# A change to a kernel

A Trainium2 kernel in raw Bass. Each change is traced through the code before it is run; then its result is given, and at the end why.

## The inputs

From the reference program:

~~~python
kernel_name = 'mk_seq_preln_d1_jaxref_r8_9b32d2'
_drawn_inputs = setup_inputs
def setup_inputs(seed: int=0):
    np.random.seed(seed)
    _w = jnp.asarray
    def _L0_attn_setup():
        import jax, jax.numpy as jnp
        import numpy as np
        B, S, E = (2, 256, 256)
        H, KVH, D = (32, 8, 64)
        ROPE_THETA = 10000.0
        def apply_rope(t, pos):
            d = t.shape[-1]
            half = d // 2
            inv_freq = 1.0 / ROPE_THETA ** (jnp.arange(half, dtype=jnp.float32) / half)
            ang = pos[:, None].astype(jnp.float32) * inv_freq[None, :]
            cos = jnp.cos(ang)[None, None]
            sin = jnp.sin(ang)[None, None]
            t1, t2 = (t[..., :half], t[..., half:])
            return jnp.concatenate([t1 * cos - t2 * sin, t1 * sin + t2 * cos], axis=-1).astype(t.dtype)
        key = jax.random.key(seed)
        ks = jax.random.split(key, 5)
        sc = 1.0 / np.sqrt(E)
        return {'x': jax.random.normal(ks[0], (B, S, E), jnp.float32), 'Wq': jax.random.normal(ks[1], (E, H * D), jnp.float32) * sc, 'Wk': jax.random.normal(ks[2], (E, KVH * D), jnp.float32) * sc, 'Wv': jax.random.normal(ks[3], (E, KVH * D), jnp.float32) * sc, 'Wo': jax.random.normal(ks[4], (H * D, E), jnp.float32) * sc}
    _L0_attn_in = _L0_attn_setup()
    def _L0_ffn_setup():
        import jax, jax.numpy as jnp
        import numpy as np
        EPS = 1e-07
        def per_token_quant_int8(x, eps=EPS):
            absmax = jnp.max(jnp.abs(x), axis=-1, keepdims=True)
            scale = jnp.maximum(absmax, eps) / 127.0
            q = jnp.clip(jnp.round(x / scale), -128, 127).astype(jnp.int8)
            return (q, scale)
        key = jax.random.key(seed)
        k1, k2, k3, k4 = jax.random.split(key, 4)
        B, S, IN, OUT = (4, 512, 256, 256)
        x = jax.random.normal(k1, (B, S, IN), dtype=jnp.float32)
        weight = jax.random.randint(k2, (OUT, IN), -127, 128, dtype=jnp.int32).astype(jnp.int8)
        w_scale = jax.random.uniform(k3, (OUT, 1), dtype=jnp.float32) * 0.01 + 0.0001
        bias = jax.random.normal(k4, (OUT,), dtype=jnp.float32)
        return {'x': x, 'weight': weight, 'w_scale': w_scale, 'bias': bias}
    _L0_ffn_in = _L0_ffn_setup()
    _d = {'L0_attn_x': _L0_attn_in['x'], 'L0_attn_Wq': _L0_attn_in['Wq'], 'L0_attn_Wk': _L0_attn_in['Wk'], 'L0_attn_Wv': _L0_attn_in['Wv'], 'L0_attn_Wo': _L0_attn_in['Wo'], 'L0_ffn_weight': _L0_ffn_in['weight'], 'L0_ffn_w_scale': _L0_ffn_in['w_scale'], 'L0_ffn_bias': _L0_ffn_in['bias']}
    _x0 = _d['L0_attn_x']
    _d['L0_attn_x'] = jax.random.normal(jax.random.fold_in(jax.random.key(seed), 1), (4, 512, 256), dtype=_x0.dtype)
    del _x0
    return _d
def setup_inputs(seed=0):
    import zlib
    import numpy as np
    out = dict(_drawn_inputs(seed))
    spreads = {}
    factors = {}
    for name, (base, spread) in spreads.items():
        noise = np.random.default_rng([zlib.crc32(name.encode()), seed]).standard_normal(out[name].shape)
        drawn = base * np.exp(spread * noise) if base else spread * noise
        out[name] = jnp.asarray(drawn.astype(out[name].dtype))
    for name, factor in factors.items():
        out[name] = (out[name] * factor).astype(out[name].dtype)
    return out
~~~

## The kernel

This version passes the check below. Parts that the changes do not touch are left out, as marked.

~~~python
import numpy as np
import concourse.bass as bass
from concourse import mybir
from contextlib import ExitStack
BATCH, SEQ, EMB = 4, 512, 256
HEADS, KV_HEADS, HEAD_DIM = 32, 8, 64
GROUP_HEADS = HEADS // KV_HEADS
LN_EPS, QUANT_EPS, QUANT_MAX = 1e-5, 1e-7, 127.0
P = 128
TOK_TILES = BATCH * SEQ // P
Q_TILES = SEQ // P
K_TILES = EMB // P
STEPS = BATCH * KV_HEADS
UNITS = Q_TILES * GROUP_HEADS
PROJ_TILES = 3
# ... lines 16 to 28 stand in the diff
                         ffn_weight: bass.AP, ffn_scale: bass.AP, ffn_bias: bass.AP,
                         cos_table: bass.AP, sin_table: bass.AP, out: bass.AP):
    f32, f32r, bf16, f16 = mybir.dt.float32, mybir.dt.float32r, mybir.dt.bfloat16, mybir.dt.float16
# ... lines 32 to 35 left out
    with ctx:
        def sb(name, shape, dt):
            return ctx.enter_context(nc.sbuf_tensor(name, shape, dt))
        def pb(name):
            return ctx.enter_context(nc.psum_tensor(name, [P, 512], f32))
        def sem(name):
            return ctx.enter_context(nc.semaphore(name))
        ident = sb("ident", [P, P], f32)
# ... lines 44 to 67 stand in the diff
        o_norm = sb("o_norm", [P, GROUP_HEADS * HEAD_DIM], f32)
        oT = sb("oT", [P, 2, 2 * P], f32r)
        stats = sb("stats", [P, TOK_TILES, 6], f32)
        mean_var = sb("mean_var", [P, TOK_TILES, 2], f32)
# ... lines 72 to 76 left out
        fw_raw = sb("fw_raw", [P, K_TILES, EMB // 4], mybir.dt.int32)
        fw_b = sb("fw_b", [P, K_TILES, EMB], bf16)
        fwT = sb("fwT", [P, K_TILES, EMB], bf16)
        fscale = sb("fscale", [P, EMB], f32)
# ... lines 81 to 101 stand in the diff
        wv_hi, wv_lo, wo_hi, wo_lo = sem("wv_hi"), sem("wv_lo"), sem("wo_hi"), sem("wo_lo")
# ... lines 103 to 115 stand in the diff
        amax_done, quant_step, q_ready, q_turned = sem("amax_done"), sem("quant_step"), sem("q_ready"), sem("q_turned")
        qT_kept, ffn_done, ffn_step, out_ready, stored = sem("qT_kept"), sem("ffn_done"), sem("ffn_step"), sem("out_ready"), sem("stored")
        block = ctx.enter_context(nc.Block())
        LAST = STEPS // 2 - 1
        def all_steps(eng, body):
# ... lines 121 to 125 left out
            body(LAST, 0, False, False)
            body(LAST, 1, False, True)
# ... lines 128 to 157 stand in the diff
                for q in range(4):
                    o = q ^ 1
                    sp.dma_start(swp[ring][32 * q:32 * q + 32, :], raw[ring][32 * o:32 * o + 32, :])\
                        .then_inc(swapped[ring], 16)
            def place_queries(it, par, j):
                T, _, _ = tile_no(it, par, j)
# ... lines 164 to 185 left out
        def _(pool):
            def load_group_weights(it, par):
# ... lines 188 to 190 left out
                nc.gpsimd.dma_start(wg_raw[par][:, :, :],
                             w_group[bass.ds(g, 1), :, :].rearrange("o (k p) n -> p (o k) n", p=P))\
                    .then_inc(wg_loaded[par], 16)
            def load_values(it, par):
# ... lines 195 to 208 stand in the diff
            nc.gpsimd.memset(zero[:, :], 0.0).then_inc(const_zeroed, 1)
            pool.wait_ge(const_zeroed, 4)
            for m in (ident, ident_b):
                nc.gpsimd.affine_select(out=m[:, :], in_=m[:, :], compare_op=ALU.not_equal, fill=1.0, base=0,
                                        pattern=[[-1, P]], channel_multiplier=1).then_inc(const_ready, 1)
            nc.gpsimd.affine_select(out=mask[:, :], in_=mask[:, :], compare_op=ALU.is_ge, fill=MASKED, base=0,
                                    pattern=[[-1, P]], channel_multiplier=1).then_inc(const_ready, 1)
            def split_group_weights(it, par):
# ... lines 217 to 220 left out
                nc.gpsimd.tensor_tensor(wg[par][:, HI, :, :], wg_raw[par][:, :, :],
                                        zero[:, :].unsqueeze(2).broadcast_to([P, K_TILES, GROUP_COLS]),
                                        ALU.add).then_inc(wg_hi, 1)
                pool.wait_ge(wg_hi, t + 1)
                nc.gpsimd.tensor_tensor(wg[par][:, LO, :, :], wg_raw[par][:, :, :],
# ... lines 226 to 238 stand in the diff
                if more:
# ... lines 240 to 245 stand in the diff
        @block.tensor
        def _(pe):
            def turn_xn(t):
# ... lines 249 to 251 left out
                for k in range(K_TILES):
                    last = nc.tensor.transpose(s_bank[t % 4][:, k * P:(k + 1) * P],
                                               xn[t % 2][:, k * P:(k + 1) * P], ident[:, :])
                last.then_inc(xn_turned, 1)
            def split_product(out_ap, left, right, n):
                for k in range(n):
                    for a, b in ((HI, HI), (HI, LO), (LO, HI)):
                        last = nc.tensor.matmul(out_ap, left(a, k), right(b, k),
                                                start=(k == 0 and (a, b) == (HI, HI)),
                                                stop=(k == n - 1 and (a, b) == (LO, HI)))
                return last
            def values(t):
                pe.wait_ge(xT_lo, t + 1)
# ... lines 265 to 275 stand in the diff
                    turn_xn(t + 1)
                values(t)
            pe.wait_ge(fw_cast, 1)
            for n in range(K_TILES):
                for k in range(K_TILES):
                    last = nc.tensor.transpose(o_bank[:, :].bitcast(bf16)[:, k * EMB + n * P:k * EMB + (n + 1) * P],
                                               fw_b[:, n, k * P:(k + 1) * P], ident_b[:, :])
            last.then_inc(fw_turned, 1)
            def project(it, par, j):
                b = (it * 2 + par) // KV_HEADS
                cols = slice(j * P, (j + 1) * P)
                if j == 0:
                    pe.wait_ge(wg_lo, it * 2 + (par + 1))
                split_product(x_bank[:, :],
                              lambda a, k: wg[par][:, a, k, cols],
                              lambda c, k: xT[:, c, k, bass.ds(b * SEQ, SEQ)], K_TILES).then_inc(proj_done, 1)
# ... lines 292 to 304 left out
                    .then_inc(scores_done, 1)
            def turn(it, par, u):
# ... lines 307 to 337 stand in the diff
            for j in range(PROJ_TILES):
                if j >= 1:
                    pe.wait_ge(raw_kept, j)
                project(0, 0, j)
            pe.wait_ge(xT_lo, TOK_TILES)
            for u in range(LAG):
                scores(0, 0, u)
            def step(it, par, first, last):
                nit, npar = following(it, par)
                T = it * 6 + (3 * par + 3)
                J = part_no(it, par, 0)
                for u in range(UNITS):
                    if u + LAG < UNITS:
                        scores(it, par, u + LAG)
# ... lines 352 to 403 stand in the diff
                pe.wait_ge(q_ready, t + 1)
                if t >= 2:
                    pe.wait_ge(qT_kept, t - 1)
                for k in range(K_TILES):
                    last = nc.tensor.transpose(t_bank[t % 2][:, :].bitcast(bf16)[:, k * P:(k + 1) * P],
                                               qi[t % 2][:, k * P:(k + 1) * P], ident_b[:, :])
                last.then_inc(q_turned, 1)
            def ffn_product(t):
# ... lines 412 to 414 left out
                for k in range(K_TILES):
                    last = nc.tensor.matmul(s_bank[t % 4][:, 0:EMB], qiT[t % 2][:, k, :], fwT[:, k, :],
# ... lines 417 to 420 left out
            for t in range(TOK_TILES):
                if t + 1 < TOK_TILES:
                    turn_quant(t + 1)
                ffn_product(t)
# ... lines 425 to 432 stand in the diff
            root(1)
            for t in range(TOK_TILES):
                act.wait_ge(xn_turned, t + 1)
                nc.scalar.activation(xT[:, HI, :, t * P:(t + 1) * P],
# ... lines 437 to 454 stand in the diff
                T, ring, _ = tile_no(it, par, j)
                act.wait_ge(rope_done, T + 1)
                if not (isinstance(it, int) and it == 0):
                    act.wait_ge(scores_done, unit_no(it, par, -UNITS))
                if j == 1:
# ... lines 460 to 466 stand in the diff
                slot = par * UNITS + u
                act.wait_ge(max_done, U + 1)
                if not (isinstance(U, int) and U < 2):
                    act.wait_ge(turned, U - 1)
                nc.scalar.activation(prob[u % 2][:, 0:n], s_bank[slot % 4][:, 0:n], ACT.Exp,
# ... lines 472 to 489 stand in the diff
                    keep_high(0, 0, j - 1)
            keep_high(0, 0, 2)
            act.wait_ge(wo_lo, WO_CHUNKS)
            for u in range(LAG - 1):
                exponentials(0, 0, u)
            def step(it, par, first, last):
                nit, npar = following(it, par)
                for u in range(UNITS):
                    keep_probT(it, par, u)
                    if u + LAG - 1 < UNITS:
# ... lines 500 to 513 stand in the diff
            for t in range(TOK_TILES):
                act.wait_ge(q_turned, t + 1)
# ... lines 516 to 520 left out
        def _(dve):
# ... lines 522 to 535 left out
            def statistics(n):
# ... lines 537 to 540 left out
                for t in range(TOK_TILES):
                    dve.wait_ge(stats_done, n * TOK_TILES + TOK_TILES)
# ... lines 543 to 549 stand in the diff
                nc.vector.tensor_scalar(xn[t % 2][:, :], resid[:, t, :], mean_var[:, t, 0:1], rstd[:, t:t + 1],
                                        ALU.subtract, ALU.mult).then_inc(xn_ready, 1)
# ... lines 552 to 557 left out
            for t in range(TOK_TILES):
                dve.wait_ge(xT_hi, t + 1)
                cols = slice(t * P, (t + 1) * P)
                nc.vector.tensor_tensor(xT[:, LO, :, cols],
                                        s_bank[t % 4][:, 0:EMB].rearrange("p (k n) -> p k n", k=K_TILES),
# ... lines 563 to 582 stand in the diff
                dve.wait_ge(scores_done, U + 1)
                nc.vector.tensor_reduce(neg_max[:, slot:slot + 1], s_bank[slot][:, 0:n], AX.X, ALU.max,
                                        negate=True).then_inc(max_done, 1)
            def normalise_output(it, par, v):
                J = part_no(it, par, v)
                at = par * UNITS + v * GROUP_HEADS
                dve.wait_ge(pv_done, J * GROUP_HEADS + GROUP_HEADS)
                if not (isinstance(J, int) and J == 0):
                    dve.wait_ge(o_normed, J)
                nc.vector.reciprocal(row_inv[:, :], row_sum[:, at:at + GROUP_HEADS]).then_inc(inv_done, 1)
                dve.wait_ge(inv_done, J + 1)
# ... lines 594 to 602 stand in the diff
                nc.vector.tensor_tensor(oT[:, LO, :], x_bank[:, 0:EMB], oT[:, HI, :].bitcast(f32),
                                        ALU.subtract).then_inc(oT_lo, 1)
            def add_product(it, par, v):
                J = part_no(it, par, v)
                b = (it * 2 + par) // KV_HEADS
                dve.wait_ge(wo_done, J + 1)
                if not (isinstance(J, int) and J == 0):
                    dve.wait_ge(resid_added, J)
# ... lines 611 to 645 stand in the diff
            dve.wait_ge(resid_added, STEPS * Q_TILES)
            statistics(1)
            for t in range(TOK_TILES):
                nc.vector.tensor_scalar(xn_all[:, t, :], resid[:, t, :], mean_var[:, t, 0:1], rstd[:, t:t + 1],
                                        ALU.subtract, ALU.mult).then_inc(xn_ready, 1)
# ... lines 651 to 655 left out
            nc.vector.tensor_scalar(in_scale[:, :], in_scale[:, :], QUANT_EPS, 1.0 / QUANT_MAX,
                                    ALU.max, ALU.mult).then_inc(quant_step, 1)
            dve.wait_ge(quant_step, 1)
            nc.vector.reciprocal(in_inv[:, :], in_scale[:, :]).then_inc(quant_step, 1)
            dve.wait_ge(quant_step, 2)
            def quantise(t):
# ... lines 662 to 688 stand in the diff
            quantise(1)
            for t in range(TOK_TILES):
                if t + 2 < TOK_TILES:
# ... lines 692 to 722 left out
~~~

## The check

Each version is built for the chip and then run in the instruction-level simulator with its race detector on. The run must end, and the outputs must be finite and agree with the reference within bounds. A version can fail by a data race, a semaphore race, a deadlock, NaN or inf, wrong values, a read of memory that it has not written, or a refusal by the build. The simulator fills memory that was never written with NaN and refuses most reads of bytes that still belong to an earlier tile.

## Change 1, to the kernel above

~~~diff
--- before.py
+++ after.py
@@ -16,13 +16,19 @@
 KEYS = 2
 GROUP_COLS = (GROUP_HEADS + 2) * HEAD_DIM
 LAG = 3
-PROJECT_AT = {0: 0, 2: 1, 4: 2}
-ROTATE_AT = {2: 0, 5: 1, 8: 2}
-HIGH_AT = {3: 0, 6: 1, 9: 2}
-LOW_AT = {4: 0, 7: 1, 10: 2}
+ATTEND_LAG = 2
+PROJECT_AT = {0: 0, 1: 1, 4: 2}
+ROTATE_AT = {3: 0, 4: 1, 7: 2}
+HIGH_AT = {5: 0, 7: 1, 10: 2}
+LOW_AT = {6: 0, 8: 1, 11: 2}
 MASKED = -3.0e38
+PROB_SCALE = 2.0 ** 14
+VALUE_SCALE = 2.0 ** 10
+EXPONENT_BITS = 0x7F800000
+LEAST_SUM = 1e-30
 ROUND_MAGIC = 1.5 * 2.0 ** 23
 HI, LO = 0, 1
+WO_STAGES = 6
 WO_CHUNKS = HEADS * HEAD_DIM // (2 * P)
 LN_STEPS = 5
 def attention_ffn_kernel(nc: bass.Bass, x: bass.AP, w_group: bass.AP, w_value: bass.AP, w_out: bass.AP,
@@ -44,24 +50,25 @@
         ident_b = sb("ident_b", [P, P], bf16)
         mask = sb("mask", [P, P], bf16)
         zero = sb("zero", [P, 1], f32)
+        ones = sb("ones", [P, P], f32)
+        pow_rows = sb("pow_rows", [P, KV_HEADS], f32)
         cos = sb("cos", [P, SEQ], f32)
         sin = sb("sin", [P, SEQ], f32)
         resid = sb("resid", [P, TOK_TILES, EMB], f32)
         xT = sb("xT", [P, 2, K_TILES, TOK_TILES * P], f32r)
-        value = sb("value", [P, TOK_TILES, KV_HEADS * HEAD_DIM], f32)
+        value = sb("value", [P, 2, TOK_TILES, KV_HEADS * HEAD_DIM], f16)
         wo = sb("wo", [P, 2, HEADS * HEAD_DIM // P, EMB], f32r)
         wv = sb("wv", [P, 2, K_TILES, KV_HEADS * HEAD_DIM], f32r)
         wg_raw = [sb(f"wg_raw{n}", [P, K_TILES, GROUP_COLS], f32) for n in range(2)]
         wg = [sb(f"wg{n}", [P, 2, K_TILES, GROUP_COLS], f32r) for n in range(2)]
-        vg = [sb(f"vg{n}", [P, Q_TILES, HEAD_DIM], f32) for n in range(2)]
+        vg = [sb(f"vg{n}", [P, 2, Q_TILES, HEAD_DIM], f16) for n in range(2)]
         qT = [sb(f"qT{n}", [P, GROUP_HEADS, SEQ], f32r) for n in range(2)]
         kT = [sb(f"kT{n}", [P, 2, SEQ], f32r) for n in range(2)]
-        raw = [sb(f"raw{n}", [P, SEQ], f32) for n in range(2)]
-        swp = [sb(f"swp{n}", [P, SEQ], f32) for n in range(2)]
-        q_hi = sb("q_hi", [P, SEQ], f32r)
-        q_lo = sb("q_lo", [P, SEQ], f32r)
+        raw = [sb(f"raw{n}", [P, SEQ], f32)[:, :] for n in range(PROJ_TILES)]
+        swp = [sb(f"swp{n}", [P, SEQ], f32)[:, :] for n in range(PROJ_TILES)]
+        q_hi, q_lo = wv[:, HI, 0, :], wv[:, HI, 1, :]
         prob = [sb(f"prob{n}", [P, SEQ], f32) for n in range(2)]
-        probT = [sb(f"probT{n}", [P, SEQ], f32) for n in range(2)]
+        probT = [sb(f"probT{n}", [P, 2, SEQ], f16) for n in range(4)]
         neg_max = sb("neg_max", [P, 4], f32)
         row_sum = sb("row_sum", [P, UNITS * 2], f32)
         row_inv = sb("row_inv", [P, GROUP_HEADS], f32)
@@ -81,21 +88,21 @@
         fbias = sb("fbias", [P, EMB], f32)
         in_scale = sb("in_scale", [P, TOK_TILES], f32)
         in_inv = sb("in_inv", [P, TOK_TILES], f32)
-        qa = sb("qa", [P, EMB], f32)
-        qb = sb("qb", [P, EMB], f32)
         qi = [sb(f"qi{n}", [P, EMB], bf16) for n in range(2)]
         qiT = [sb(f"qiT{n}", [P, K_TILES, P], bf16) for n in range(2)]
-        scaled = sb("scaled", [P, EMB], f32)
         ffn16 = sb("ffn16", [P, EMB], f16)
-        wo_stage = [ap[:, :].rearrange("p (t n) -> p t n", n=EMB) for ap in (*prob, *probT)]
-        xn_all = value[:, 0:TOK_TILES // 2, :].rearrange("p t (u n) -> p (t u) n", n=EMB)
+        wo_stage = [prob[0][:, :], prob[1][:, :]] + [probT[n][:, :, :].rearrange("p a n -> p (a n)").bitcast(f32)
+                                                     for n in range(4)]
+        wv_abs, wv_pow, wv_inv = swp, swp[0], swp[1]
+        qa, qb, scaled = raw[0][:, 0:EMB], raw[1][:, 0:EMB], swp[0][:, 0:EMB]
+        xn_all = value[:, 0, :, :].bitcast(f32)
         s_bank = [pb(f"s_bank{n}") for n in range(4)]
         t_bank = [pb(f"t_bank{n}") for n in range(2)]
         o_bank = pb("o_bank")
         x_bank = pb("x_bank")
         const_zeroed, const_ready = sem("const_zeroed"), sem("const_ready")
         x_loaded, wv_loaded = sem("x_loaded"), sem("wv_loaded")
-        wo_loaded = [sem(f"wo_loaded{n}") for n in range(4)]
+        wo_loaded = [sem(f"wo_loaded{n}") for n in range(WO_STAGES)]
         tables_loaded, ffn_loaded = sem("tables_loaded"), sem("ffn_loaded")
         wg_loaded = [sem(f"wg_loaded{n}") for n in range(2)]
         vg_loaded = [sem(f"vg_loaded{n}") for n in range(2)]
@@ -103,13 +110,14 @@
         wg_hi, wg_lo = sem("wg_hi"), sem("wg_lo")
         stats_done, aggr_done, ln_step, root_done = sem("stats_done"), sem("aggr_done"), sem("ln_step"), sem("root_done")
         xn_ready, xn_turned, xT_hi, xT_lo = sem("xn_ready"), sem("xn_turned"), sem("xT_hi"), sem("xT_lo")
-        v_done, v_kept = sem("v_done"), sem("v_kept")
+        v_done, v_hi, v_lo = sem("v_done"), sem("v_hi"), sem("v_lo")
+        wv_step, wv_summed, pow_spread, pow_kept = sem("wv_step"), sem("wv_summed"), sem("pow_spread"), sem("pow_kept")
         proj_done, raw_kept = sem("proj_done"), sem("raw_kept")
-        swapped = [sem(f"swapped{n}") for n in range(2)]
-        rope_part, rope_done, hi_kept, lo_kept = sem("rope_part"), sem("rope_done"), sem("hi_kept"), sem("lo_kept")
+        swapped = [sem(f"swapped{n}") for n in range(PROJ_TILES)]
+        rope_first, rope_second, rope_done, hi_kept, lo_kept = sem("rope_first"), sem("rope_second"), sem("rope_done"), sem("hi_kept"), sem("lo_kept")
         q_placed = [sem(f"q_placed{n}") for n in range(2)]
         scores_done, max_done, exp_done = sem("scores_done"), sem("max_done"), sem("exp_done")
-        turned, probT_kept, pv_done = sem("turned"), sem("probT_kept"), sem("pv_done")
+        turned, probT_hi, probT_lo, pv_done = sem("turned"), sem("probT_hi"), sem("probT_lo"), sem("pv_done")
         inv_done, o_normed, o_turned = sem("inv_done"), sem("o_normed"), sem("o_turned")
         oT_hi, oT_lo, wo_done, resid_added = sem("oT_hi"), sem("oT_lo"), sem("wo_done"), sem("resid_added")
         fw_cast, fw_turned, fwT_kept = sem("fw_cast"), sem("fw_turned"), sem("fwT_kept")
@@ -128,30 +136,35 @@
         def following(it, par):
             return (it, 1) if par == 0 else (it + 1, 0)
         def tile_no(it, par, j):
-            return it * 6 + (3 * par + j), (3 * par + j) % 2, it * 3 + (3 * par + j) // 2
+            return it * (2 * PROJ_TILES) + (PROJ_TILES * par + j), j, it * 2 + par
         def unit_no(it, par, u):
             return it * (2 * UNITS) + (par * UNITS + u)
         def part_no(it, par, v):
             return it * (2 * Q_TILES) + (par * Q_TILES + v)
+        def query_part(it, par, v):
+            if v >= 0:
+                return it, par, v
+            return (it - 1, 1, v + Q_TILES) if par == 0 else (it, 0, v + Q_TILES)
         def query_tile(v):
             return Q_TILES - 1 - v
         @block.sync
         def _(sp):
+            for k in range(K_TILES):
+                sp.dma_start(raw[k][:, :], w_value[k * P:(k + 1) * P, :]).then_inc(wv_loaded, 16)
             for b in range(BATCH):
                 sp.dma_start(resid[:, b * Q_TILES:(b + 1) * Q_TILES, :],
                              x_tiles[:, b * Q_TILES:(b + 1) * Q_TILES, :]).then_inc(x_loaded, 16)
-            for k in range(K_TILES):
-                sp.dma_start(raw[k][:, :], w_value[k * P:(k + 1) * P, :]).then_inc(wv_loaded, 16)
             sp.dma_start(cos[:, :], cos_table).then_inc(tables_loaded, 16)
             sp.dma_start(sin[:, :], sin_table).then_inc(tables_loaded, 16)
-            for c in range(WO_CHUNKS):
-                if c >= 4:
-                    sp.wait_ge(wo_lo, c - 3)
-                sp.dma_start(wo_stage[c % 4], w_out[c * 2 * P:(c + 1) * 2 * P, :].rearrange("(t p) n -> p t n", p=P))\
-                    .then_inc(wo_loaded[c % 4], 16)
             sp.dma_start(fw_raw[:, :, :], ffn_weight.rearrange("(t p) k -> p t k", p=P)).then_inc(ffn_loaded, 16)
             sp.dma_start(fscale[:, :], ffn_scale.rearrange("n o -> o n").partition_broadcast(P)).then_inc(ffn_loaded, 16)
             sp.dma_start(fbias[:, :], ffn_bias.rearrange("(o n) -> o n", o=1).partition_broadcast(P)).then_inc(ffn_loaded, 16)
+            for c in range(WO_CHUNKS):
+                if c >= WO_STAGES:
+                    sp.wait_ge(wo_lo, c - WO_STAGES + 1)
+                sp.dma_start(wo_stage[c % WO_STAGES].rearrange("p (t n) -> p t n", n=EMB),
+                             w_out[c * 2 * P:(c + 1) * 2 * P, :].rearrange("(t p) n -> p t n", p=P))\
+                    .then_inc(wo_loaded[c % WO_STAGES], 16)
             def swap_halves(it, par, j):
                 T, ring, _ = tile_no(it, par, j)
                 sp.wait_ge(raw_kept, T + 1)
@@ -195,14 +208,16 @@
                 s = it * 2 + par
                 b, g = s // KV_HEADS, s % KV_HEADS
                 if isinstance(s, int) and s == 0:
-                    pool.wait_ge(v_kept, TOK_TILES)
+                    pool.wait_ge(v_lo, TOK_TILES)
                 if not (isinstance(it, int) and it == 0):
                     pool.wait_ge(pv_done, unit_no(it, par, -UNITS))
-                nc.gpsimd.dma_start(vg[par][:, :, :],
-                             value[:, bass.ds(b * Q_TILES, Q_TILES), bass.ds(g * HEAD_DIM, HEAD_DIM)])\
-                    .then_inc(vg_loaded[par], 16)
+                for a in (HI, LO):
+                    nc.gpsimd.dma_start(vg[par][:, a, :, :], value[:, a, bass.ds(b * Q_TILES, Q_TILES),
+                                                                   bass.ds(g * HEAD_DIM, HEAD_DIM)])\
+                        .then_inc(vg_loaded[par], 16)
             for par in range(2):
                 load_group_weights(0, par)
+            nc.gpsimd.memset(ones[:, :], 1.0).then_inc(const_ready, 1)
             nc.gpsimd.memset(ident[:, :], 0.0).then_inc(const_zeroed, 1)
             nc.gpsimd.memset(ident_b[:, :], 0.0).then_inc(const_zeroed, 1)
             nc.gpsimd.memset(mask[:, :], 0.0).then_inc(const_zeroed, 1)
@@ -226,13 +241,16 @@
                                         wg[par][:, HI, :, :].bitcast(f32), ALU.subtract).then_inc(wg_lo, 1)
             for par in range(2):
                 split_group_weights(0, par)
-            for c in range(WO_CHUNKS):
-                pool.wait_ge(wo_loaded[c % 4], 16 * (c // 4) + 16)
-                rows = slice(2 * c, 2 * c + 2)
-                nc.gpsimd.tensor_copy(wo[:, HI, rows, :], wo_stage[c % 4]).then_inc(wo_hi, 1)
-                pool.wait_ge(wo_hi, c + 1)
-                nc.gpsimd.tensor_tensor(wo[:, LO, rows, :], wo_stage[c % 4],
-                                        wo[:, HI, rows, :].bitcast(f32), ALU.subtract).then_inc(wo_lo, 1)
+            def rotate_second(it, par, j):
+                T, ring, use = tile_no(it, par, j)
+                pool.wait_ge(swapped[ring], use * 64 + 64)
+                nc.gpsimd.tensor_tensor(swp[ring][:, :], swp[ring][:, :], sin[:, :], ALU.mult).then_inc(rope_second, 1)
+                pool.wait_ge(rope_second, T + 1)
+                pool.wait_ge(rope_first, T + 1)
+                nc.gpsimd.tensor_tensor(raw[ring][:, :], raw[ring][:, :], swp[ring][:, :], ALU.add).then_inc(rope_done, 1)
+            pool.wait_ge(tables_loaded, 32)
+            for j in range(PROJ_TILES):
+                rotate_second(0, 0, j)
             load_values(0, 0)
             def step(it, par, first, last):
                 more = not (isinstance(it, int) and it == LAST)
@@ -240,6 +258,8 @@
                     load_group_weights(it + 1, par)
                 if not last:
                     load_values(*following(it, par))
+                    for j in range(PROJ_TILES):
+                        rotate_second(*following(it, par), j)
                 if more:
                     split_group_weights(it + 1, par)
             all_steps(pool, step)
@@ -265,11 +285,22 @@
                 if t == 0:
                     pe.wait_ge(wv_lo, K_TILES)
                 if t >= 2:
-                    pe.wait_ge(v_kept, t - 1)
+                    pe.wait_ge(v_lo, t - 1)
                 split_product(t_bank[t % 2][:, :],
                               lambda a, k: xT[:, a, k, t * P:(t + 1) * P],
                               lambda b, k: wv[:, b, k, :], K_TILES).then_inc(v_done, 1)
-            pe.wait_ge(const_ready, 3)
+            pe.wait_ge(const_ready, 4)
+            pe.wait_ge(wv_step, K_TILES)
+            for k in range(K_TILES):
+                last = nc.tensor.matmul(o_bank[:, :], ones[:, :], wv_abs[k][:, :], start=(k == 0), stop=(k == K_TILES - 1))
+            last.then_inc(wv_summed, 1)
+            pe.wait_ge(wv_step, K_TILES + 2)
+            for g in range(KV_HEADS):
+                for a in range(2):
+                    last = nc.tensor.matmul(x_bank[HEAD_DIM * a:HEAD_DIM * (a + 1), g:g + 1],
+                                            wv_pow[:, g * HEAD_DIM:(g + 1) * HEAD_DIM], ident[:, 0:1],
+                                            start=True, stop=True)
+            last.then_inc(pow_spread, 1)
             turn_xn(0)
             for t in range(TOK_TILES):
                 if t + 1 < TOK_TILES:
@@ -307,31 +338,36 @@
                 i, U, ring = query_tile(u // GROUP_HEADS), unit_no(it, par, u), u % 2
                 pe.wait_ge(exp_done, U + 1)
                 if not (isinstance(U, int) and U < 2):
-                    pe.wait_ge(probT_kept, U - 1)
+                    pe.wait_ge(probT_lo, U - 1)
                 for k in range(i + 1):
                     last = nc.tensor.transpose(t_bank[ring][:, k * P:(k + 1) * P],
                                                prob[ring][:, k * P:(k + 1) * P], ident[:, :])
                 last.then_inc(turned, 1)
             def attend(it, par, u):
-                i, h, U, ring = query_tile(u // GROUP_HEADS), u % GROUP_HEADS, unit_no(it, par, u), u % 2
-                pe.wait_ge(probT_kept, U + 1)
+                h, U, ring, i = u % GROUP_HEADS, unit_no(it, par, u), u % 4, query_tile(u // GROUP_HEADS)
+                pe.wait_ge(probT_lo, U + 1)
                 if u == 0:
-                    pe.wait_ge(vg_loaded[par], it * 16 + 16)
+                    pe.wait_ge(vg_loaded[par], it * 32 + 32)
                 if h == 0 and not (isinstance(U, int) and U == 0):
                     pe.wait_ge(o_normed, part_no(it, par, u // GROUP_HEADS))
                 for k in range(i + 1):
-                    last = nc.tensor.matmul(o_bank[:, h * HEAD_DIM:(h + 1) * HEAD_DIM],
-                                            probT[ring][:, k * P:(k + 1) * P], vg[par][:, k, :],
-                                            start=(k == 0), stop=(k == i))
+                    for a, b in ((HI, HI), (HI, LO), (LO, HI)):
+                        last = nc.tensor.matmul(o_bank[:, h * HEAD_DIM:(h + 1) * HEAD_DIM],
+                                                probT[ring][:, a, k * P:(k + 1) * P], vg[par][:, b, k, :],
+                                                start=(k == 0 and (a, b) == (HI, HI)),
+                                                stop=(k == i and (a, b) == (LO, HI)))
                 last.then_inc(pv_done, 1)
             def turn_output(it, par, v):
-                pe.wait_ge(o_normed, part_no(it, par, v) + 1)
+                J = part_no(it, par, v)
+                pe.wait_ge(o_normed, J + 1)
+                if not (isinstance(J, int) and J == 0):
+                    pe.wait_ge(resid_added, J)
                 for a in range(2):
                     last = nc.tensor.transpose(x_bank[:, a * P:(a + 1) * P], o_norm[:, a * P:(a + 1) * P], ident[:, :])
                 last.then_inc(o_turned, 1)
             def out_product(it, par, v):
-                g = (it * 2 + par) % KV_HEADS
-                pe.wait_ge(oT_lo, part_no(it, par, v) + 1)
+                g, J = (it * 2 + par) % KV_HEADS, part_no(it, par, v)
+                pe.wait_ge(oT_lo, J + 1)
                 split_product(x_bank[:, EMB:2 * EMB],
                               lambda a, k: oT[:, a, k * P:(k + 1) * P],
                               lambda c, k: wo[:, c, g * 2 + k, :], 2).then_inc(wo_done, 1)
@@ -352,52 +388,30 @@
                     elif not last:
                         scores(nit, npar, u + LAG - UNITS)
                     turn(it, par, u)
-                    if u >= 1:
-                        attend(it, par, u - 1)
+                    if u >= ATTEND_LAG:
+                        attend(it, par, u - ATTEND_LAG)
                     elif not first:
-                        attend(it - 1 if par == 0 else it, 1 - par, UNITS - 1)
-                    if u == 0 and not last:
-                        if first:
-                            pe.wait_ge(raw_kept, T)
+                        attend(it - 1 if par == 0 else it, 1 - par, UNITS + u - ATTEND_LAG)
+                    if u in PROJECT_AT and not last:
+                        j = PROJECT_AT[u]
+                        if j == 1 or first:
+                            pe.wait_ge(raw_kept, T + j)
                         else:
-                            pe.wait_ge(resid_added, J - 1)
-                        project(nit, npar, 0)
-                    if u == 1 and not first:
-                        if last:
-                            pe.wait_ge(resid_added, J - 1)
-                        else:
-                            pe.wait_ge(raw_kept, T + 1)
-                        turn_output(it - 1 if par == 0 else it, 1 - par, Q_TILES - 1)
-                    if u == 2 and not last:
-                        if first:
-                            pe.wait_ge(raw_kept, T + 1)
-                        else:
-                            pe.wait_ge(oT_lo, J)
-                        project(nit, npar, 1)
-                    if u == 3 and not first:
-                        if not last:
+                            pe.wait_ge(resid_added, J - 1 if j == 0 else J)
+                        project(nit, npar, j)
+                    if u % 4 == 2 and not (first and u == 2):
+                        if u == 2 and not last:
                             pe.wait_ge(raw_kept, T + 2)
-                        out_product(it - 1 if par == 0 else it, 1 - par, Q_TILES - 1)
-                    if u == 4 and not last:
-                        if first:
-                            pe.wait_ge(raw_kept, T + 2)
-                        else:
-                            pe.wait_ge(resid_added, J)
-                        project(nit, npar, 2)
-                    if u % 4 == 1 and u > 4:
-                        i = u // 4 - 1
-                        if i == 0 and not last:
+                        if u == 6 and not last:
                             pe.wait_ge(raw_kept, T + 3)
-                        else:
-                            pe.wait_ge(resid_added, J + i)
-                        turn_output(it, par, i)
-                    if u % 4 == 3 and u > 4:
+                        turn_output(*query_part(it, par, u // 4 - 1))
+                    if u % 4 == 3 and not (first and u == 3):
                         if first and u == 7:
                             pe.wait_ge(wo_lo, WO_CHUNKS)
-                        out_product(it, par, u // 4 - 1)
+                        out_product(*query_part(it, par, u // 4 - 1))
             all_steps(pe, step)
-            attend(LAST, 1, UNITS - 1)
-            pe.wait_ge(resid_added, STEPS * Q_TILES - 1)
+            for u in range(UNITS - ATTEND_LAG, UNITS):
+                attend(LAST, 1, u)
             turn_output(LAST, 1, Q_TILES - 1)
             out_product(LAST, 1, Q_TILES - 1)
             def turn_quant(t):
@@ -425,8 +439,17 @@
         @block.scalar
         def _(act):
             for k in range(K_TILES):
-                act.wait_ge(wv_loaded, 32)
+                act.wait_ge(wv_step, K_TILES + 4 + k)
                 nc.scalar.activation(wv[:, HI, k, :], raw[k][:, :], ACT.Copy).then_inc(wv_hi, 1)
+            def keep_value(t):
+                act.wait_ge(v_done, t + 1)
+                nc.scalar.activation(value[:, HI, t, :], t_bank[t % 2][:, :], ACT.Copy).then_inc(v_hi, 1)
+            def scale_wo(c):
+                if c == 0:
+                    act.wait_ge(pow_kept, 1)
+                act.wait_ge(wo_loaded[c % WO_STAGES], 16 * (c // WO_STAGES) + 16)
+                nc.scalar.activation(wo[:, HI, 2 * c:2 * c + 2, :].rearrange("p t n -> p (t n)"), wo_stage[c % WO_STAGES],
+                                     ACT.Copy, scale=pow_rows[:, c:c + 1]).then_inc(wo_hi, 1)
             def root(n):
                 act.wait_ge(ln_step, n)
                 nc.scalar.activation(root_t[:, :], ve[:, :], ACT.Sqrt).then_inc(root_done, 1)
@@ -437,18 +460,18 @@
                                      s_bank[t % 4][:, 0:EMB].rearrange("p (k n) -> p k n", k=K_TILES),
                                      ACT.Copy).then_inc(xT_hi, 1)
                 if t >= 1:
-                    act.wait_ge(v_done, t)
-                    nc.scalar.activation(value[:, t - 1, :], t_bank[(t - 1) % 2][:, :], ACT.Copy).then_inc(v_kept, 1)
-            act.wait_ge(v_done, TOK_TILES)
-            nc.scalar.activation(value[:, TOK_TILES - 1, :], t_bank[(TOK_TILES - 1) % 2][:, :], ACT.Copy).then_inc(v_kept, 1)
+                    keep_value(t - 1)
+                if t % 2 == 1:
+                    scale_wo(t // 2)
+            keep_value(TOK_TILES - 1)
             act.wait_ge(fw_turned, 1)
             nc.scalar.activation(fwT[:, :, :].rearrange("p k n -> p (k n)"), o_bank[:, :].bitcast(bf16)[:, 0:2 * EMB],
                                  ACT.Copy).then_inc(fwT_kept, 1)
             def keep_raw(it, par, j):
                 T, ring, _ = tile_no(it, par, j)
                 act.wait_ge(proj_done, T + 1)
-                if not (isinstance(T, int) and T < 2):
-                    act.wait_ge(lo_kept, T - 1)
+                if not (isinstance(T, int) and T < PROJ_TILES):
+                    act.wait_ge(lo_kept, T - 2)
                 nc.scalar.activation(raw[ring][:, :], x_bank[:, :], ACT.Copy,
                                      scale=(1.0 if j == KEYS else HEAD_DIM ** -0.5)).then_inc(raw_kept, 1)
             def keep_high(it, par, j):
@@ -460,7 +483,7 @@
                     act.wait_ge(q_placed[0], it * 128 + (64 * par + 64))
                 elif j == 0 and not (isinstance(T, int) and T == 0):
                     act.wait_ge(q_placed[1], it * 128 + 64 * par)
-                dst = kT[par][:, HI, :] if j == KEYS else q_hi[:, :]
+                dst = kT[par][:, HI, :] if j == KEYS else q_hi
                 nc.scalar.activation(dst, raw[ring][:, :], ACT.Copy).then_inc(hi_kept, 1)
             def exponentials(it, par, u):
                 U, n = unit_no(it, par, u), (query_tile(u // GROUP_HEADS) + 1) * P
@@ -472,18 +495,18 @@
                                      bias=neg_max[:, slot % 4:slot % 4 + 1],
                                      accum_out=row_sum[:, slot:slot + 1]).then_inc(exp_done, 1)
             def keep_probT(it, par, u):
-                U, ring, n = unit_no(it, par, u), u % 2, (query_tile(u // GROUP_HEADS) + 1) * P
+                U, n = unit_no(it, par, u), (query_tile(u // GROUP_HEADS) + 1) * P
                 act.wait_ge(turned, U + 1)
-                if not (isinstance(U, int) and U < 2):
-                    act.wait_ge(pv_done, U - 1)
-                nc.scalar.activation(probT[ring][:, 0:n], t_bank[ring][:, 0:n], ACT.Copy).then_inc(probT_kept, 1)
+                if not (isinstance(U, int) and U < 4):
+                    act.wait_ge(pv_done, U - 3)
+                nc.scalar.activation(probT[u % 4][:, HI, 0:n], t_bank[u % 2][:, 0:n], ACT.Copy,
+                                     scale=PROB_SCALE).then_inc(probT_hi, 1)
             def keep_oT(it, par, v):
                 J = part_no(it, par, v)
                 act.wait_ge(o_turned, J + 1)
                 if not (isinstance(J, int) and J == 0):
                     act.wait_ge(wo_done, J)
                 nc.scalar.activation(oT[:, HI, :], x_bank[:, 0:EMB], ACT.Copy).then_inc(oT_hi, 1)
-            act.wait_ge(v_kept, TOK_TILES)
             for j in range(PROJ_TILES):
                 keep_raw(0, 0, j)
                 if j >= 1:
@@ -500,14 +523,12 @@
                         exponentials(it, par, u + LAG - 1)
                     elif not last:
                         exponentials(nit, npar, u + LAG - 1 - UNITS)
-                    if u == 1 and not first:
-                        keep_oT(it - 1 if par == 0 else it, 1 - par, Q_TILES - 1)
                     if u in PROJECT_AT and not last:
                         keep_raw(nit, npar, PROJECT_AT[u])
                     if u in HIGH_AT and not last:
                         keep_high(nit, npar, HIGH_AT[u])
-                    if u % 4 == 1 and u > 4:
-                        keep_oT(it, par, u // 4 - 1)
+                    if u % 4 == 2 and not (first and u == 2):
+                        keep_oT(*query_part(it, par, u // 4 - 1))
             all_steps(act, step)
             keep_oT(LAST, 1, Q_TILES - 1)
             root(2 + LN_STEPS)
@@ -543,7 +564,34 @@
                     nc.vector.bn_aggr(mean_var[:, t, :], stats[:, t, :]).then_inc(aggr_done, 1)
                 dve.wait_ge(aggr_done, (n + 1) * TOK_TILES)
                 normaliser(n)
+            dve.wait_ge(wv_loaded, 32)
+            for k in range(K_TILES):
+                nc.vector.scalar_tensor_tensor(out=wv_abs[k][:, :], in0=raw[k][:, :], scalar=-1.0, in1=raw[k][:, :],
+                                               op0=ALU.mult, op1=ALU.max).then_inc(wv_step, 1)
+            dve.wait_ge(wv_summed, 1)
+            nc.vector.tensor_scalar(wv_pow[:, :], o_bank[:, :], LEAST_SUM, None, ALU.max).then_inc(wv_step, 1)
+            dve.wait_ge(wv_step, K_TILES + 1)
+            bits = wv_pow[:, :].bitcast(mybir.dt.int32)
+            nc.vector.tensor_scalar(bits, bits, EXPONENT_BITS, None, ALU.bitwise_and).then_inc(wv_step, 1)
+            dve.wait_ge(wv_step, K_TILES + 2)
+            nc.vector.reciprocal(wv_inv[:, :], wv_pow[:, :]).then_inc(wv_step, 1)
+            dve.wait_ge(wv_step, K_TILES + 3)
+            for k in range(K_TILES):
+                nc.vector.scalar_tensor_tensor(out=raw[k][:, :], in0=raw[k][:, :], scalar=VALUE_SCALE, in1=wv_inv[:, :],
+                                               op0=ALU.mult, op1=ALU.mult).then_inc(wv_step, 1)
+            dve.wait_ge(pow_spread, 1)
+            nc.vector.tensor_copy(pow_rows[:, :], x_bank[:, 0:KV_HEADS]).then_inc(pow_kept, 1)
             statistics(0)
+            def value_low(t):
+                dve.wait_ge(v_hi, t + 1)
+                nc.vector.tensor_tensor(value[:, LO, t, :], t_bank[t % 2][:, :], value[:, HI, t, :],
+                                        ALU.subtract).then_inc(v_lo, 1)
+            def wo_low(c):
+                dve.wait_ge(wo_hi, c + 1)
+                nc.vector.scalar_tensor_tensor(out=wo[:, LO, 2 * c:2 * c + 2, :].rearrange("p t n -> p (t n)"),
+                                               in0=wo_stage[c % WO_STAGES], scalar=pow_rows[:, c:c + 1],
+                                               in1=wo[:, HI, 2 * c:2 * c + 2, :].rearrange("p t n -> p (t n)").bitcast(f32),
+                                               op0=ALU.mult, op1=ALU.subtract).then_inc(wo_lo, 1)
             def normalise(t):
                 if t >= 2:
                     dve.wait_ge(xn_turned, t - 1)
@@ -563,20 +611,28 @@
                                         xT[:, HI, :, cols].bitcast(f32), ALU.subtract).then_inc(xT_lo, 1)
                 if t + 2 < TOK_TILES:
                     normalise(t + 2)
+                if t >= 1:
+                    value_low(t - 1)
+                if t % 2 == 1:
+                    wo_low(t // 2)
+            value_low(TOK_TILES - 1)
             dve.wait_ge(ffn_loaded, 48)
             nc.vector.tensor_copy(fw_b[:, :, :], fw_raw[:, :, :].bitcast(mybir.dt.int8)).then_inc(fw_cast, 1)
             dve.wait_ge(tables_loaded, 32)
-            def rotate(it, par, j):
+            def rotate_first(it, par, j):
                 T, ring, use = tile_no(it, par, j)
                 dve.wait_ge(swapped[ring], use * 64 + 64)
-                nc.vector.tensor_tensor(raw[ring][:, :], raw[ring][:, :], cos[:, :], ALU.mult).then_inc(rope_part, 1)
-                nc.vector.tensor_tensor(swp[ring][:, :], swp[ring][:, :], sin[:, :], ALU.mult).then_inc(rope_part, 1)
-                dve.wait_ge(rope_part, T * 2 + 2)
-                nc.vector.tensor_tensor(raw[ring][:, :], raw[ring][:, :], swp[ring][:, :], ALU.add).then_inc(rope_done, 1)
+                nc.vector.tensor_tensor(raw[ring][:, :], raw[ring][:, :], cos[:, :], ALU.mult).then_inc(rope_first, 1)
+            def keep_probT_low(it, par, u):
+                U, n = unit_no(it, par, u), (query_tile(u // GROUP_HEADS) + 1) * P
+                dve.wait_ge(probT_hi, U + 1)
+                nc.vector.scalar_tensor_tensor(out=probT[u % 4][:, LO, 0:n], in0=t_bank[u % 2][:, 0:n], scalar=PROB_SCALE,
+                                               in1=probT[u % 4][:, HI, 0:n], op0=ALU.mult, op1=ALU.subtract)\
+                    .then_inc(probT_lo, 1)
             def keep_low(it, par, j):
                 T, ring, _ = tile_no(it, par, j)
                 dve.wait_ge(hi_kept, T + 1)
-                high, low = (kT[par][:, HI, :], kT[par][:, LO, :]) if j == KEYS else (q_hi[:, :], q_lo[:, :])
+                high, low = (kT[par][:, HI, :], kT[par][:, LO, :]) if j == KEYS else (q_hi, q_lo)
                 nc.vector.tensor_tensor(low, raw[ring][:, :], high.bitcast(f32), ALU.subtract).then_inc(lo_kept, 1)
             def maxima(it, par, u):
                 U, slot, n = unit_no(it, par, u), (par * UNITS + u) % 4, (query_tile(u // GROUP_HEADS) + 1) * P
@@ -594,9 +650,10 @@
                 if not (isinstance(J, int) and J == 0):
                     dve.wait_ge(o_turned, J)
                 heads = lambda ap: ap.rearrange("p (h d) -> p h d", d=HEAD_DIM)
-                nc.vector.tensor_tensor(heads(o_norm[:, :]), heads(o_bank[:, 0:GROUP_HEADS * HEAD_DIM]),
-                                        row_inv[:, :].unsqueeze(2).broadcast_to([P, GROUP_HEADS, HEAD_DIM]),
-                                        ALU.mult).then_inc(o_normed, 1)
+                nc.vector.scalar_tensor_tensor(out=heads(o_norm[:, :]), in0=heads(o_bank[:, 0:GROUP_HEADS * HEAD_DIM]),
+                                               scalar=1.0 / (PROB_SCALE * VALUE_SCALE),
+                                               in1=row_inv[:, :].unsqueeze(2).broadcast_to([P, GROUP_HEADS, HEAD_DIM]),
+                                               op0=ALU.mult, op1=ALU.mult).then_inc(o_normed, 1)
             def keep_oT_low(it, par, v):
                 J = part_no(it, par, v)
                 dve.wait_ge(oT_hi, J + 1)
@@ -611,35 +668,32 @@
                 tile = resid[:, bass.ds(b * Q_TILES + query_tile(v), 1), :].rearrange("p o n -> p (o n)")
                 nc.vector.tensor_tensor(tile, x_bank[:, EMB:2 * EMB], tile, ALU.add).then_inc(resid_added, 1)
             for j in range(PROJ_TILES):
-                rotate(0, 0, j)
-                keep_low(0, 0, j)
+                rotate_first(0, 0, j)
+                if j >= 1:
+                    keep_low(0, 0, j - 1)
+            keep_low(0, 0, KEYS)
             for u in range(LAG):
                 maxima(0, 0, u)
             def step(it, par, first, last):
                 nit, npar = following(it, par)
-                pit, ppar = (it - 1, 1) if par == 0 else (it, 0)
                 for u in range(UNITS):
+                    if u % 4 == 0 and not (first and u < 8):
+                        add_product(*query_part(it, par, u // 4 - 2))
                     if u + LAG < UNITS:
                         maxima(it, par, u + LAG)
                     elif not last:
                         maxima(nit, npar, u + LAG - UNITS)
-                    if u == 0 and not first:
-                        normalise_output(pit, ppar, Q_TILES - 1)
-                    if u == 1 and not first:
-                        keep_oT_low(pit, ppar, Q_TILES - 1)
-                    if u == 3 and not first:
-                        add_product(pit, ppar, Q_TILES - 1)
-                    if u in (4, 8, 12):
-                        normalise_output(it, par, u // 4 - 1)
-                    if u in (5, 9, 13):
-                        keep_oT_low(it, par, u // 4 - 1)
+                    if u % 4 == 3 and not (first and u == 3):
+                        keep_oT_low(*query_part(it, par, u // 4 - 1))
+                    keep_probT_low(it, par, u)
+                    if u % 4 == 1 and not (first and u == 1):
+                        normalise_output(*query_part(it, par, u // 4 - 1))
                     if u in LOW_AT and not last:
                         keep_low(nit, npar, LOW_AT[u])
-                    if u in (7, 11, 15):
-                        add_product(it, par, u // 4 - 1)
                     if u in ROTATE_AT and not last:
-                        rotate(nit, npar, ROTATE_AT[u])
+                        rotate_first(nit, npar, ROTATE_AT[u])
             all_steps(dve, step)
+            add_product(LAST, 1, Q_TILES - 2)
             normalise_output(LAST, 1, Q_TILES - 1)
             keep_oT_low(LAST, 1, Q_TILES - 1)
             add_product(LAST, 1, Q_TILES - 1)
@@ -662,27 +716,27 @@
                 at = 2 + 2 * t
                 if t >= 1:
                     dve.wait_ge(q_ready, t)
-                nc.vector.tensor_scalar(qa[:, :], xn_all[:, t, :], in_inv[:, t:t + 1], QUANT_MAX,
+                nc.vector.tensor_scalar(qa, xn_all[:, t, :], in_inv[:, t:t + 1], QUANT_MAX,
                                         ALU.mult, ALU.min).then_inc(quant_step, 1)
                 dve.wait_ge(quant_step, at + 1)
-                nc.vector.tensor_scalar(qb[:, :], qa[:, :], -QUANT_MAX - 1.0, ROUND_MAGIC,
+                nc.vector.tensor_scalar(qb, qa, -QUANT_MAX - 1.0, ROUND_MAGIC,
                                         ALU.max, ALU.add).then_inc(quant_step, 1)
                 dve.wait_ge(quant_step, at + 2)
                 if t >= 2:
                     dve.wait_ge(q_turned, t - 1)
-                nc.vector.tensor_scalar(qi[t % 2][:, :], qb[:, :], ROUND_MAGIC, None,
+                nc.vector.tensor_scalar(qi[t % 2][:, :], qb, ROUND_MAGIC, None,
                                         ALU.subtract).then_inc(q_ready, 1)
             def finish(t):
                 dve.wait_ge(ffn_done, t + 1)
                 if t >= 1:
                     dve.wait_ge(ffn_step, 3 * t - 1)
-                nc.vector.scalar_tensor_tensor(out=scaled[:, :], in0=s_bank[t % 4][:, 0:EMB],
+                nc.vector.scalar_tensor_tensor(out=scaled, in0=s_bank[t % 4][:, 0:EMB],
                                                scalar=in_scale[:, t:t + 1], in1=fscale[:, :],
                                                op0=ALU.mult, op1=ALU.mult).then_inc(ffn_step, 1)
                 dve.wait_ge(ffn_step, 3 * t + 1)
                 if t >= 1:
                     dve.wait_ge(out_ready, t)
-                nc.vector.tensor_tensor(ffn16[:, :], scaled[:, :], fbias[:, :], ALU.add).then_inc(ffn_step, 2)
+                nc.vector.tensor_tensor(ffn16[:, :], scaled, fbias[:, :], ALU.add).then_inc(ffn_step, 2)
                 dve.wait_ge(ffn_step, 3 * t + 3)
                 nc.vector.tensor_tensor(resid[:, t, :], resid[:, t, :], ffn16[:, :], ALU.add).then_inc(out_ready, 1)
             quantise(0)
~~~

### Trace

1. Hunks in order.
 - Constants: new project, rotate, high and low schedules, scales, `ATTEND_LAG`, `WO_STAGES` 6.
 - Buffers: `ones` and `pow_rows` added; `value`, `vg`, `probT` become f16 hi/lo pairs; `probT` has 4 rings; `raw`/`swp` have 3 rings; `q_hi`/`q_lo` alias `wv`.
 - Aliases: `wo_stage` over `prob`/`probT`, `wv_abs`/`wv_pow`/`wv_inv` over `swp`, `qa`/`qb`/`scaled` over `raw`/`swp`, `xn_all` over `value`.
 - Semaphores: `v_hi`, `v_lo`, `wv_step`, `wv_summed`, `pow_spread`, `pow_kept`, rope and probT pairs.
 - SP: load order and stages. Pool: two `vg` DMAs, `rotate_second`; the wo split is removed.
 - PE: column sums, power spread, three-product attend, new x_bank order.
 - ACT: scaled `wo`, `probT` HI. DVE: scaling prologue, LO parts, moved calls; end aliases.

2. Space, bytes per partition. Constants and tables 5696; resid 16384; xT, value, wo 32768 each; wv 8192; wg_raw 6144; wg 12288; vg 2048; qT 16384; kT 8192; raw and swp 6144 each; prob 4096; probT 8192. That is 198208. The small row buffers, o_norm, oT, stats and mean_var bring 201984. `xn` and the small norm vectors (declarations left out) are about 2304; the FFN weights, scales, qi, qiT and ffn16 add about 7300. The total is near 211600, against about 208 KiB usable (by the Trainium skill's SBUF page). Margin is about 1.2 KiB; it fits if the left-out declarations are only `xn` and small vectors. PSUM is still eight banks.

3. Prologue on `wv_step`. DVE increments: abs 1, 2; max 3; and 4; reciprocal 5; scaled raw 6, 7. PE waits 2 before the ones matmul and 4 before the spread. ACT waits `K_TILES + 4 + k`, which is 6 and 7, matching the scaled rows. Is `wv_pow` written over `wv_abs[0]` while PE reads it? `dve.wait_ge(wv_summed, 1)` precedes it. `wv_inv` over `swp[1]` comes after the same wait. `const_ready` reaches 4: ones, two identities, mask.

4. Power values. The ones matmul leaves every partition with the column sum, and the mask keeps the exponent. The immediate 0x7F800000 is used on an int32 view; the skill's page on DVE scalar operands states that bit-vector immediates are raw 32-bit patterns. The spread takes `wv_pow[:, g*64:...]` as stationary and `ident[:, 0:1]` as moving, so output partition d is the power of column 64g+d. It is written at partitions 0 and 64, covering all 128 rows and columns 0 to 7 before `pow_rows` reads them. A wo row in chunk c at partition p belongs to group c, dimension p%64, so `pow_rows[:, c:c+1]` is right. The factor 1/pow on values cancels pow on wo; `1.0 / (PROB_SCALE * VALUE_SCALE)` removes the rest.

5. Range. Column sums of |wv| are near 12.8, so pow is 8, and value is about 128 times its old size. Its bound is 1024 × 2 × 16 = 32768, under the f16 maximum. Probabilities reach 16384. Hi plus lo keeps about 22 bits.

6. Value and wo loop. At t ACT keeps value t-1 after `v_done` t; DVE makes its LO after `v_hi`; PE `values(t)` waits `v_lo` t-1 before reusing t_bank[t%2]. For t=2: value 0 LO comes at DVE trip 1, which needs PE `values(0)`. No cycle. `scale_wo(c)` runs at odd t, c 0..7, and `wo_low(c)` follows on DVE. SP for c=6 waits `wo_lo` 1, for c=7 `wo_lo` 2: the stage is free. ACT waits `wo_lo` 8 before writing prob.

7. Does `q_hi` overwrite `wv` while PE still uses it? `keep_high(0,0,0)` waits `rope_done`, which depends on `raw_kept`, then `proj_done`, then PE products issued after all values. The Trainium skill's TensorE page says matmuls complete in program order. Closed. `raw[0]` being written by `keep_raw` with no wait for T<3 closes by the same `proj_done`, behind `wv_lo`.

8. Rings of three. Tile T waits `lo_kept` T-2, that is tile T-3 finished. `swapped[ring]` gains 64 per use and use = it*2+par. DVE and Pool both wait it, and Pool's add waits both `rope_second` and `rope_first` at T+1. Pool's in-place work is per partition, and every reused Pool result has a semaphore wait.

9. SP order. DVE rotates j=1 at u=4 but keeps low j=0 at u=6. If SP placed queries 0 before swapping tile 1, this would be a cycle, and the prologue `rotate_first(0,0,1)` before `keep_low(0,0,0)` would cycle too. The SP loop is left out; swap 0, swap 1, place 0, swap 2 satisfies every printed wait. It remains an unseen condition, not a finding.

10. x_bank, middle step with first part J.
 - u=0: project 0 waits `resid_added` J-1, given by DVE's add at the top of u=0.
 - u=1: project 1 waits `raw_kept` T+1, from ACT u=0.
 - u=2: turn v=-1 waits `raw_kept` T+2 and `resid_added` J-1.
 - u=3: out product. u=4: project 2 waits J, added at DVE u=4.
 - u=6: turn v=0 waits `raw_kept` T+3, from ACT u=4.

 Later turns wait the previous add. No two engines share the bank.

11. Cycle test at u=1..3. PE u=1 attends old unit 15; DVE u=1 then normalises; PE u=2 attends unit 0 after that `o_normed` and turns the output; ACT u=2 keeps oT; DVE u=3 keeps its LO after `maxima(6)`, whose scores are issued at the top of PE u=3; PE u=3 multiplies. Each wait points backwards. In the first step, part 0 is normalised at u=5, turned at 6, multiplied at 7, added at 8. Tail: units 14 and 15 are attended, `add_product(LAST, 1, Q_TILES - 2)` lifts `resid_added` to the last turn's target. Closed.

12. `probT`: HI waits `pv_done` U-3 (unit U-4 read), LO waits `probT_hi`, PE turns into t_bank after `probT_lo` U-1, so both readers of unit U-2 are done. `vg`: two DMAs make 32 per trip, waited as `it * 32 + 32`; reload waits all former units' `pv_done`, reached at PE u=1, before Pool's rotation is needed at u=3.

13. End aliases. `xn_all` is [P,16,256] f32 over value's HI half and is written after the last `resid_added`, which follows all `vg` loads. `qa`, `qb`, `scaled` follow the last rotation through `lo_kept`.

14. Forecast: no fault found. The riskiest new access is `q_hi` over `wv`, closed by the `proj_done` chain. Remaining doubt lies in the unseen SP order, the small space margin and the builder's acceptance of `ACT.Copy` with a per-partition scale. A pass is expected.

Verdict before the run: it passes the check (chance of passing: 78 in 100).

### Result

The version passed the check.

## Why change 1 passed

A near version failed with a data race:

~~~text
PsumBankConflict: PSUM bank conflict (core 0): DVE READ(o_bank) and the earlier PE WRITE(o_bank) both use PSUM bank 6, partitions 0-31, and nothing orders them: the earlier instruction is PE instruction #298 and engine DVE is only synchronized with PE instructions through #283.
Prior Instruction I-952 :  PE Matmult out=[dt.float32@o_bank_set+256:[[512, 128], [1, 64]]] in=[dt.float16@vg0_set+128:[[512, 128], [1, 64]], dt.float16@probT0_set+768:[[1024, 128], [1, 128]]] start_tensor_calc=False stop_tensor_calc=True tile_size=(128, 128) tile_position=(0, 0)  update:S[pv_done]++1
[cut]
~~~

From that version to this one (the hunks that bear on the fault; 2 others are left out):

~~~diff
--- before.py
+++ after.py
@@ -148,6 +148,4 @@
         def query_tile(v):
             return Q_TILES - 1 - v
-        def o_half(v):
-            return o_bank[:, (v % 2) * EMB:(v % 2 + 1) * EMB]
         @block.sync
         def _(sp):
@@ -351,10 +349,9 @@
                 if u == 0:
                     pe.wait_ge(vg_loaded[par], it * 32 + 32)
-                v = u // GROUP_HEADS
-                if h == 0 and not (isinstance(U, int) and v < 2):
-                    pe.wait_ge(o_normed, part_no(it, par, v) - 1)
+                if h == 0 and not (isinstance(U, int) and U == 0):
+                    pe.wait_ge(o_normed, part_no(it, par, u // GROUP_HEADS))
                 for k in range(i + 1):
                     for a, b in ((HI, HI), (HI, LO), (LO, HI)):
-                        last = nc.tensor.matmul(o_half(v)[:, h * HEAD_DIM:(h + 1) * HEAD_DIM],
+                        last = nc.tensor.matmul(o_bank[:, h * HEAD_DIM:(h + 1) * HEAD_DIM],
                                                 probT[ring][:, a, k * P:(k + 1) * P], vg[par][:, b, k, :],
                                                 start=(k == 0 and (a, b) == (HI, HI)),
@@ -653,5 +651,5 @@
                     dve.wait_ge(o_turned, J)
                 heads = lambda ap: ap.rearrange("p (h d) -> p h d", d=HEAD_DIM)
-                nc.vector.scalar_tensor_tensor(out=heads(o_norm[:, :]), in0=heads(o_half(v)),
+                nc.vector.scalar_tensor_tensor(out=heads(o_norm[:, :]), in0=heads(o_bank[:, 0:GROUP_HEADS * HEAD_DIM]),
                                                scalar=1.0 / (PROB_SCALE * VALUE_SCALE),
                                                in1=row_inv[:, :].unsqueeze(2).broadcast_to([P, GROUP_HEADS, HEAD_DIM]),
~~~

The place where the near version broke is `o_bank`: PE accumulates four heads' outputs there and DVE reads them in `normalise_output`.

Two lines alternate them. DVE waits `pv_done` for all four heads of a part. Before head 0 of the next part, PE executes `pe.wait_ge(o_normed, part_no(it, par, u // GROUP_HEADS))`, so every earlier part has been read.

The near version gave alternate parts alternate halves through `o_half` and waited for one `o_normed` fewer. The halves are disjoint columns, but 512 fp32 columns are one 2 KiB bank. The message fits: the matmul at `o_bank_set+256`, with `probT0_set+768` (LO, k=2) and `vg0_set+128` (HI, k=2), is the last product of a v=1 unit with u=4. DVE is likely reading part 0's half, synchronized with PE only through #283, while the write is #298.

The deciding rule is the PSUM page of the Trainium skill: two engines on one bank and quadrant at once collide, whatever the columns, and the ordering must be by bank. The message agrees. On a chip, if the two accesses overlap in time, this would be an error, mostly with wrong data (not run).

The trace in hindsight. Step 11 decided it: "PE u=2 attends unit 0 after that `o_normed`" is the order that keeps `o_bank` single-user. It was checked as a cycle, not named as a bank hazard; step 14 ranked `q_hi` over `wv` riskier.

Step 12 is false in "before Pool's rotation is needed at u=3": u=3 is DVE's `rotate_first`, which does not wait for Pool. The first printed wait on Pool's `rope_done` is `keep_high` at u=5, so the conclusion stands.

Step 2 rested on left-out declarations and step 9 on the left-out SP loop. The pass settles those for this build and run, and the builder's acceptance of `ACT.Copy` with a per-partition scale.

To carry over. When a change lets one engine write a PSUM tensor while another still reads it, check that the waits separate them by bank and quadrant; disjoint column halves of one 2 KiB bank do not.
